# A change to a kernel

A Trainium2 kernel in raw Bass for eight cores. Each change is traced through the code before it is run; then its result is given, and at the end why.

## The inputs

From the reference program:

~~~python
kernel_name = 'mk_lm_tower_d2_tok_ids2048_r4_9e42ef'
~~~

The reference program's inputs, by name, type and shape, before any split over the cores:

~~~text
x: int32 [4, 512]
L0_tok_ts_w: float32 [129]
L0_tok_pos_w: float32 [1023]
L0_attn_wq_a: float32 [384, 512]
L0_attn_q_norm_w: float32 [384]
L0_attn_wq_b: float32 [3072, 384]
L0_attn_wkv_a: float32 [192, 512]
L0_attn_kv_norm_w: float32 [128]
L0_attn_wkv_b: float32 [4096, 128]
L0_attn_wo: float32 [512, 2048]
L0_ffn_w_gate_up: float32 [2816, 512]
L0_ffn_w_down: float32 [512, 1408]
L1_attn_wq: float32 [512, 512]
L1_attn_wk: float32 [512, 256]
L1_attn_wv: float32 [512, 256]
L1_attn_wo: float32 [512, 512]
L1_ffn_c_fc: float32 [512, 2048]
L1_ffn_c_proj: float32 [512, 2048]
~~~

## The kernel

This version passes the check below. Parts that the changes do not touch are left out, as marked.

~~~python
from contextlib import ExitStack
import numpy as np
import concourse.bass as bass
from concourse import mybir
F32 = mybir.dt.float32
F32R = mybir.dt.float32r
BF16 = mybir.dt.bfloat16
I32 = mybir.dt.int32
ALU = mybir.AluOpType
ACT = mybir.ActivationFunctionType
AX = mybir.AxisListType.X
P = 128
NCORES = 8
S = 512
D = 512
TT = S // P
NT = TT
KT = D // P
QT = TT // 2
NH = 16
LORA = 128
QLORA = 384
QK = QLORA // P
ROPE = 64
QKV0 = QLORA + LORA + ROPE
SCALE0 = float(LORA + ROPE) ** -0.5
INTER = 1408
# ... lines 28 to 30 left out
PAIRS, HALVES, HALF = NH // 2, NH, S // 2
# ... lines 32 to 37 left out
MAGIC = 12582912.0
W0_AHEAD = 4
C_ID, C_MASK, C_ROPEK, C_RQ1, C_RK1, C_OWN, C_N = 0, 128, 256, 768, 1024, 1280, 1282
C_ROPEQ, C_ALL = C_N, C_N + 2 * S
def constants(half):
    c = np.zeros((P, C_ALL), np.float32)
    r = np.arange(P)
    c[:, C_ID:C_ID + P] = np.eye(P)
    c[:, C_MASK:C_MASK + P] = np.where(r[None, :] <= r[:, None], 0.0, -1e30)
    pos = np.arange(S, dtype=np.float32)
    inv = (1.0 / 10000.0 ** (np.arange(0, ROPE, 2, dtype=np.float32) / ROPE)).astype(np.float32)
# ... lines 49 to 55 stand in the diff
    ang = (pos[:, None] * inv[None, :]).astype(np.float32)
    cos, sin = np.cos(ang), np.sin(ang)
    t = np.concatenate([np.repeat(cos, 2, 1), np.stack([-sin, sin], -1).reshape(S, HD)], 1)
    t = t.reshape(TT, P, 2 * HD)
    c[:, C_RK1:C_RK1 + TT * 2 * HD] = t.transpose(1, 0, 2).reshape(P, -1)
    t = t[QT * half:QT * (half + 1)] * SCALE1
    c[:, C_RQ1:C_RQ1 + QT * 2 * HD] = t.transpose(1, 0, 2).reshape(P, -1)
    c[:, C_OWN + half] = 1.0
    return c
S_TS, S_QN, S_KV, S_GRP, S_ID32, S_EXT, S_N = 0, 8, 11, 12, 13, 45, 61
def small_rows(ts_w, q_norm_w, kv_norm_w, following):
    c = np.zeros((P, S_N), np.float32)
    r = np.arange(P)
    c[:, S_TS:S_TS + PASSES] = np.repeat(ts_w[:BUCKETS].reshape(PASSES, BPP).T, P // BPP, axis=0)
    c[:, S_QN:S_QN + QK] = q_norm_w.reshape(QK, P).T
    c[:, S_KV] = kv_norm_w
    c[:, S_GRP] = r // 32
    c[:, S_ID32:S_ID32 + 32] = (r[:, None] % 32 == np.arange(32)[None, :])
    c[:, S_EXT:S_EXT + NT * 4] = np.concatenate([following.reshape(NT * 4, 32).T] * 4, 0).view(np.float32)
    return c
def tower_kernel(nc, a, out):
    ctx = ExitStack()
    with ctx:
        def sb(name, shape, dt=F32, c=ctx, side="left"):
            return c.enter_context(nc.sbuf_tensor(name, shape, dt, side=side))
        def sem(name, c=ctx):
            return c.enter_context(nc.semaphore(name))
# ... lines 83 to 88 left out
        PS = ctx.enter_context(nc.psum_tensor("PS", [P, 8, 512], F32))
        H = sb("H", [P, NT, D])
        CST = sb("CST", [P, C_N])
        IDB = sb("IDB", [P, P], BF16)
        MASKB = sb("MASKB", [P, P], BF16)
        STAT = sb("STAT", [P, TT, 6])
        MV = sb("MV", [P, TT, 2])
        NHALF = sb("NHALF", [P, 2 * TT])
# ... lines 97 to 100 left out
        ident = CST[:, C_ID:C_ID + P]
# ... lines 102 to 112 left out
        def barrier(eng, clears=False):
# ... lines 114 to 134 left out
        WQN = sb("WQN", [P, W0_AHEAD, QLORA], F32, arena_l, "right")
# ... lines 136 to 141 left out
        OPS = sb("OPS", [P, NOP, S], F32R, arena_h)
# ... lines 143 to 148 left out
        TRIG = sb("TRIG", [P, 2, S], F32, arena_h)
        PARTS = 2
        SPAN = 4 * S // PARTS
        with ExitStack() as ar:
            XB = sb("XB", [P, S], I32, ar)
            EXTF = sb("EXTF", [P, NT * 4], F32, ar)
            BITS = sb("BITS", [P, 2, 4 * S], I32, ar)
            EXB = sb("EXB", [P, 2, 4 * S], BF16, ar)
            MSK = sb("MSK", [P, PASSES, 4 * S], BF16, ar)
            POSW = sb("POSW", [P, S + D - P], F32, ar)
# ... lines 159 to 164 left out
            SQ = sb("SQ", [P, 2, QLORA + LORA], F32, ar)
# ... lines 166 to 168 left out
            KR = sb("KR", [P, 2, 2, ROPE], F32, ar)
            QL = sb("QL", [P, 2, QLORA], F32, ar)
            CN = sb("CN", [P, 2, LORA], F32, ar)
            KP = sb("KP", [P, 2, 2 * ROPE], F32, ar)
# ... lines 173 to 193 left out
        RAW_Q, RAW_C = PS[:, RAW_BANK, 0:QLORA], PS[:, RAW_BANK, QLORA:QLORA + LORA]
        RAW_K, KP_TURNED = PS[:, ROPE_BANK, 0:ROPE], PS[:, ROPE_BANK, P:2 * P]
        C_TURNED = PS[:, TURN_BANK0, QLORA:QLORA + LORA]
        def part(t, u, x):
# ... lines 198 to 213 left out
        def rope_weights(eng, p):
            eng.dma_start(WR[:, p % 2, :, :], a["wpe"][p].rearrange("(k p) c -> p k c", p=P)).then_inc(wr_loaded[p % 2], 16)
        def split_weights(eng, h):
# ... lines 217 to 222 left out
            eng.tensor_tensor(WL[:, u, :, :], WQ[:, u, :, :], WH[:, u, :, :].bitcast(F32), ALU.subtract)\
               .then_inc(wl_ready, 1)
        def split_rope_weights(eng, p):
# ... lines 226 to 231 left out
            eng.tensor_tensor(WRL[:, u, :, :], WR[:, u, :, :], WRH[:, u, :, :].bitcast(F32), ALU.subtract)\
               .then_inc(rl_ready, 1)
        def e_sync(eng):
# ... lines 235 to 237 left out
            eng.dma_start(POSW[:, :], bass.AP(a["pos_w"].tensor, 0, [[1, P], [1, S + D - P]])).then_inc(s_pos, 16)
# ... lines 239 to 241 left out
            for h in range(NH):
# ... lines 243 to 248 left out
                if h == 8:
# ... lines 250 to 252 left out
                    eng.dma_start(TRIG[:, :, :], a["consts"][:, C_ROPEQ:].rearrange("p (r n) -> p r n", r=2))\
                       .then_inc(trig_loaded, 16)
            eng.wait_ge(trig_loaded, 16)
        def e_pool(eng):
            eng.memset(NHALF[:, :], -0.5).then_inc(s_pre, 1)
            eng.memset(ONES[:, :], 1.0).then_inc(s_pre, 1)
            def value_low(n):
                eng.wait_ge(hi_ready, HIS * (n + 1))
                f = OPS[:, :, n * P:(n + 1) * P]
                eng.tensor_tensor(f[:, VLO, :], CN[:, n % 2, :], f[:, VH, :].bitcast(F32), ALU.subtract).then_inc(vlo_ready, 1)
# ... lines 263 to 265 left out
            def rms(n):
                eng.wait_ge(ssq_ready, 2 * n + 2)
                eng.tensor_scalar(MSQ[:, n, :], SSQ[:, n, :], 1e-6, 1.0, ALU.add, ALU.mult).then_inc(msq_ready, 1)
# ... lines 269 to 286 left out
        def e_act(eng):
            def exponent(n):
                if n >= 2:
                    eng.wait_ge(mask_ready, (n - 1) * PASSES)
                for x in range(PARTS):
                    eng.wait_ge(expo_ready, PARTS * n + x + 1)
                    eng.activation(part(EXB, n % 2, x), part(BITS, n % 2, x), ACT.Relu, bias=-127.0).then_inc(exb_ready, 1)
            def weights(*heads):
                for h in heads:
# ... lines 296 to 299 left out
                    eng.activation(flat(WQKE[:, u, :, :]), PS[:, QK_BANK, 0:QLORA], ACT.Copy).then_inc(wqk_sb, 1)
                    eng.wait_ge(wvo_ps, h + 1)
                    eng.activation(head_out_weights(h), PS[:, VO_BANK, :], ACT.Copy, scale=KVW).then_inc(wvo_sb, 1)
            def xnt(n):
# ... lines 304 to 306 left out
                eng.activation(flat(XNT[:, n % 2, :, :]), PS[:, XT_BANK0, :], ACT.Copy).then_inc(xt_ready, 1)
            def squares(n):
                eng.wait_ge(raw_ps, n + 1)
                eng.activation(SQ[:, n % 2, QLORA:], RAW_C, ACT.Square, scale=LORA ** -0.5,
                               accum_out=SSQ[:, n, 0:1]).then_inc(ssq_ready, 1)
                eng.activation(SQ[:, n % 2, 0:QLORA], RAW_Q, ACT.Square, scale=QLORA ** -0.5,
                               accum_out=SSQ[:, n, 1:2]).then_inc(ssq_ready, 1)
            def latents(n):
# ... lines 315 to 318 left out
                eng.activation(CN[:, n % 2, :], RAW_C, ACT.Copy, scale=RMS[:, n, 0:1]).then_inc(latent_ready, 1)
                eng.activation(QL[:, n % 2, :], RAW_Q, ACT.Copy, scale=RMS[:, n, 1:2]).then_inc(latent_ready, 1)
            def high(n):
                f = OPS[:, :, n * P:(n + 1) * P]
                eng.wait_ge(kt_ps, n + 1)
                eng.activation(f[:, KH, :], KP_TURNED, ACT.Copy).then_inc(hi_ready, 1)
                for k in range(QK):
                    eng.activation(f[:, QH + k, :], PS[:, TURN_BANK0, k * P:(k + 1) * P], ACT.Copy, scale=QNS[:, k:k + 1])\
                       .then_inc(hi_ready, 1)
                eng.activation(f[:, CH_, :], C_TURNED, ACT.Copy, scale=KVW).then_inc(hi_ready, 1)
                eng.activation(f[:, VH, :], CN[:, n % 2, :], ACT.Copy).then_inc(hi_ready, 1)
            eng.dma_start(XB[:, :], a["x"].to_broadcast([P, S])).then_inc(s_ids, 16)
# ... lines 331 to 365 left out
        def e_dve(eng):
            def table_parts():
                k = 0
                for part in range(3):
                    src = TSC if part == 0 else TSR[:, part - 1, :]
                    eng.tensor_copy(TSH[:, part, :], src).then_inc(s_tab, 1)
                    eng.wait_ge(s_tab, k + 1)
                    eng.tensor_copy(TSF[:, part, :], TSH[:, part, :]).then_inc(s_tab, 1)
                    eng.wait_ge(s_tab, k + 2)
                    k += 2
                    if part < 2:
                        eng.tensor_tensor(TSR[:, part, :], src, TSF[:, part, :], ALU.subtract).then_inc(s_tab, 1)
                        k += 1
                        eng.wait_ge(s_tab, k)
                for part in range(3):
                    eng.tensor_tensor(TAB[:, part, :, :], ID32.unsqueeze(1).to_broadcast([P, PASSES, 32]),
                                      TSF[:, part, :].unsqueeze(2).to_broadcast([P, PASSES, 32]), ALU.mult).then_inc(s_tab, 1)
            def expo(n):
                if n >= 2:
                    eng.wait_ge(exb_ready, PARTS * (n - 1))
                for r in range(4):
                    eng.tensor_scalar(BITS[:, n % 2, r * S:(r + 1) * S].bitcast(F32), XB[:, :], EXTF[:, 4 * n + r:4 * n + r + 1],
                                      None, ALU.subtract).then_inc(diff_ready, 1)
                for x in range(PARTS):
                    eng.wait_ge(diff_ready, 4 * n + 4 // PARTS * (x + 1))
                    b = part(BITS, n % 2, x)
                    eng.tensor_scalar(b, b, 1, 24, ALU.logical_shift_left, ALU.logical_shift_right).then_inc(expo_ready, 1)
            def masks(n, q0, q1):
                for q in range(q0, q1):
# ... lines 395 to 398 left out
                    eng.tensor_scalar(MSK[:, q, :], EXB[:, n % 2, :], GRP, float(BPP * q),
                                      ALU.subtract, ALU.is_equal).then_inc(mask_ready, 1)
            def add_pos(n):
# ... lines 402 to 404 left out
                eng.tensor_tensor(H[:, n, :], PS[:, n % 2, :], POSW[:, n * P:n * P + D], ALU.add).then_inc(h_ready, 1)
            def moments(n):
# ... lines 407 to 411 left out
                eng.tensor_scalar(LNS[:, LSQ, n:n + 1], MV[:, n, 1:2], 1e-5, None, ALU.add).then_inc(ln_var_ready, 1)
            def norm(n):
# ... lines 414 to 416 left out
                eng.tensor_scalar(XN[:, n % 2, :], H[:, n, :], MV[:, n, 0:1], LNS[:, LRSTD, n:n + 1], ALU.subtract, ALU.mult)\
                   .then_inc(xn_ready, 1)
            def rope_key(n):
# ... lines 420 to 425 left out
                ropek = CST[:, C_ROPEK + n * 2 * ROPE:C_ROPEK + (n + 1) * 2 * ROPE]
                eng.tensor_tensor(KR[:, u, 0, :], RAW_K, ropek[:, 0:ROPE], ALU.mult).then_inc(kr_done, 1)
                eng.tensor_tensor(KR[:, u, 1, 0:32], RAW_K[:, 32:64], ropek[:, ROPE:ROPE + 32], ALU.mult).then_inc(kr_done, 1)
                eng.tensor_tensor(KR[:, u, 1, 32:64], RAW_K[:, 0:32], ropek[:, ROPE + 32:2 * ROPE], ALU.mult).then_inc(kr_done, 1)
                eng.wait_ge(kr_done, n * 3 + 3)
                for r in range(2):
                    eng.tensor_tensor(KP[:, u, r * ROPE:(r + 1) * ROPE], KR[:, u, 0, :], KR[:, u, 1, :],
                                      ALU.add).then_inc(kp_ready, 1)
            def low(n):
                f = OPS[:, :, n * P:(n + 1) * P]
                eng.wait_ge(hi_ready, HIS * n + 1)
                eng.tensor_tensor(f[:, KLO, :], KP_TURNED, f[:, KH, :].bitcast(F32), ALU.subtract).then_inc(lo_ready, 1)
                eng.wait_ge(hi_ready, HIS * n + QK + 2)
                for k in range(QK):
                    eng.scalar_tensor_tensor(f[:, QLO + k, :], PS[:, TURN_BANK0, k * P:(k + 1) * P], QNS[:, k:k + 1],
                                             f[:, QH + k, :].bitcast(F32), ALU.mult, ALU.subtract).then_inc(lo_ready, 1)
                eng.scalar_tensor_tensor(f[:, CLO, :], C_TURNED, KVW, f[:, CH_, :].bitcast(F32),
                                         ALU.mult, ALU.subtract).then_inc(lo_ready, 1)
# ... lines 444 to 462 left out
            eng.tensor_copy(IDB[:, :], ident).then_inc(s_pre, 1)
# ... lines 464 to 489 left out
        def e_pe(eng):
# ... lines 491 to 503 left out
            def buckets(n, q0, q1):
                for q in range(q0, q1):
# ... lines 506 to 508 left out
                    for part in range(3):
                        for r in range(4):
                            mm = eng.matmul(PS[32 * r:32 * r + 32, n % 2, :], TAB[:, part, q, :],
                                            MSK[:, q, r * S:(r + 1) * S],
                                            start=(q == 0 and part == 0), stop=(q == PASSES - 1 and part == 2))
                    mm.then_inc(mask_used, 1)
            def xt(n):
# ... lines 516 to 520 left out
                for k in range(KT):
                    mm = eng.transpose(PS[:, XT_BANK0, k * P:(k + 1) * P], XN[:, n % 2, k * P:(k + 1) * P], ident)
                mm.then_inc(xt_ps, 1)
            def raw(n, *tiles):
                for k in tiles:
# ... lines 526 to 532 left out
                    eng.matmul(PS[:, RAW_BANK, :], XNT[:, n % 2, k, :], WA[:, k, 0:QLORA + LORA], start=(k == 0), stop=(k == KT - 1))
                    mm = eng.matmul(RAW_K, XNT[:, n % 2, k, :], WA[:, k, QLORA + LORA:], start=(k == 0), stop=(k == KT - 1))
                if k == KT - 1:
                    mm.then_inc(raw_ps, 1)
            def turn(n):
# ... lines 538 to 541 left out
                eng.transpose(KP_TURNED, KP[:, u, :], ident)
                eng.wait_ge(latent_ready, 2 * n + 2)
                eng.transpose(C_TURNED, CN[:, u, :], ident)
                for k in range(QK):
                    mm = eng.transpose(PS[:, TURN_BANK0, k * P:(k + 1) * P], QL[:, u, k * P:(k + 1) * P], ident)
# ... lines 547 to 590 left out
        CUT, RING = INTER // 2, 3
# ... lines 592 to 596 left out
        FW = sb("FW", [P, RING, CUT], F32, arena_q, "right")
# ... lines 598 to 600 left out
        fw_in = [sem("fw_in%d" % i) for i in range(RING)]
# ... lines 602 to 611 left out
        def ring_load(eng, i):
            if i >= RING:
                eng.wait_ge(fw_used, i - RING + 1)
            if i < T1:
                src = a["w_gate_up"].rearrange("(p t) k -> t p k", p=P)[i]
            elif i < NATURAL:
                t, c = divmod(i - T1, 2)
                src = a["w_down"].rearrange("(p t) k -> t p k", p=P)[t][:, c * CUT:(c + 1) * CUT]
            elif i < NATURAL + KT * 4:
                k, c = divmod(i - NATURAL, 4)
                src = a["w1T"][k * P:(k + 1) * P, c * CUT:(c + 1) * CUT]
            else:
                k = i - NATURAL - KT * 4
                src = a["w2T"][k * P:(k + 1) * P, :]
            eng.dma_start(FW[:, i % RING, 0:ring_cols(i)], src).then_inc(fw_in[i % RING], 16)
# ... lines 627 to 641 left out
            else:
                k = i - SUMS // 2
                src = a["c_projT"][k * P:(k + 1) * P, :]
            eng.dma_start(WVO[:, i % SRING, :], src).then_inc(gs_in[i % SRING], 16)
        def sum_act(eng, i):
            w = WVO[:, i % SRING, :]
            eng.wait_ge(gs_in[i % SRING], 16 * (i // SRING + 1))
            eng.activation(w, w, ACT.Abs, accum_out=GABS[:, i:i + 1]).then_inc(gs_used, 1)
        def head_pieces(h):
            if 1 <= h <= SCALE_AT:
                return range(PEAKS * (h - 1), PEAKS * h)
# ... lines 653 to 659 stand in the diff
                   for r in range(2) for c0, c1 in ((0, ROWS1), (ROWS1, ROWS1 + ROWS2))]
            if h == SCALE_AT + 1:
                eng.wait_ge(fw_scale, 2)
                for r in range(2):
                    eng.dma_start(scr[2 * r], FSC[:, r, 0:T1]).then_inc(fw_scr, 16)
                    eng.dma_start(scr[2 * r + 1], FSC[:, r, T1:]).then_inc(fw_scr, 16)
            if h == SCALE_AT + 2:
                eng.wait_ge(fw_scr, 64)
                eng.dma_start(SW[:, :], scale_scr[1:2].to_broadcast([P, ROWS1 + ROWS2])).then_inc(fw_rows, 16)
            if h == NH:
                eng.wait_ge(fw_mul, TURNED)
                eng.dma_start(SW[:, :], scale_scr[0:1].to_broadcast([P, ROWS1 + ROWS2])).then_inc(fw_rows, 16)
        def weight_peak(eng, i):
            eng.wait_ge(fw_in[i % RING], 16 * (i // RING + 1))
            ins = eng.tensor_reduce(FAM[:, i:i + 1], FW[:, i % RING, 0:ring_cols(i)], AX, ALU.max, apply_absolute_value=True)
# ... lines 675 to 690 left out
        def weight_mul(eng, i):
            w = FW[:, i % RING, 0:ring_cols(i)]
            eng.wait_ge(fw_in[i % RING], 16 * (i // RING + 1))
# ... lines 694 to 696 left out
        def weight_round(eng, i):
            eng.wait_ge(fw_mul, i - NATURAL + 1)
            eng.tensor_scalar(piece_rows(i)[1], FW[:, i % RING, 0:ring_cols(i)], MAGIC, MAGIC, ALU.add, ALU.subtract)\
               .then_inc(fw_used, 1)
        def head_muls(h):
            if h < MULS_AT:
                return range(0)
            return range(NATURAL + MULS * (h - MULS_AT), NATURAL + MULS * (h + 1 - MULS_AT))
        def weight_dve(eng, h, j):
            if h < SCALE_AT:
                weight_peak(eng, PEAKS * h + j)
            elif h == SCALE_AT and j == 0:
                weight_scales(eng)
            elif h > MULS_AT and j < MULS:
                weight_round(eng, head_muls(h - 1)[j])
        with ExitStack() as ar:
# ... lines 713 to 724 stand in the diff
            OTL = sb("OTL", [P, 2, S], F32R, ar)
            VOH = sb("VOH", [P, 2, D], F32R, ar)
            VOL = sb("VOL", [P, 2, D], F32R, ar)
        arena_q.close()
        arena_h.close()
        arena_w.close()
        WB = sb("WB", [P, KT, 2 * D])
        WO1 = sb("WO1", [P, KT, D])
        PIECE, PIECES = FF // 2, 4 * KT
        GRING = 3
# ... lines 735 to 753 left out
        def mean_dve(eng):
            eng.wait_ge(mean_ps, 1)
            sums = PS[:, 4, 0:SUMS].rearrange("p (w i) -> p w i", w=2)
            eng.tensor_reduce(WSUM[:, :], sums, AX, ALU.add).then_inc(mean_ready, 1)
# ... lines 758 to 761 left out
        def piece_round(eng, i):
# ... lines 763 to 766 left out
            eng.tensor_scalar(w, w, WSC[:, scale:scale + 1], MAGIC, ALU.mult, ALU.add).then_inc(piece_rounded, 1)
        def piece_cut(eng, i):
            w = GW[:, i % GRING, :]
            eng.wait_ge(piece_rounded, i + 1)
            eng.tensor_scalar(w, w, MAGIC - 1.0, MAGIC + 1.0, ALU.max, ALU.min).then_inc(piece_clipped, 1)
        def piece_out(eng, i):
            if i < PIECES // 2:
                q = CFQ[:, i // 2, (i % 2) * PIECE:(i % 2 + 1) * PIECE]
            else:
                k = 2 * (i - PIECES // 2)
# ... lines 777 to 783 stand in the diff
        ot_ps = sem("ot_ps")
# ... lines 785 to 802 stand in the diff
            return h + 1 + (part or 0)
        def weights_low(eng, h):
            u, (ready, count) = h % 2, vo_at(h)
# ... lines 806 to 811 stand in the diff
                        eng.wait_ge(wqk_out[u], 16 * (NH // 2))
                if h >= 2:
                    eng.wait_ge(wl_ready, h - 1)
                    head_weights(eng, h % 2, h)
                if h % 2 == 0 and h // 2 + 2 < PAIRS:
# ... lines 817 to 828 stand in the diff
                if h < VO_POOL:
                    weights_low(eng, h)
                for i in head_muls(h):
                    weight_mul(eng, i)
                if h + 2 < NH:
                    split_weights(eng, h + 2)
                if h % 2 == 0 and h // 2 + 2 < PAIRS:
                    split_rope_weights(eng, h // 2 + 2)
            for n in range(2):
                rstd_pool(eng, n, MV, f_moments_ready, f_var_ready, f_rstd_ready)
                fx_norm_pool(eng, n)
        def a_dve(eng):
            def query_low(h, u):
                eng.wait_ge(qn_hi, h + 1)
# ... lines 843 to 863 stand in the diff
                eng.tensor_reduce(NMX[:, u, i:i + 1], PS[:, bank, col:col + (i + 1) * P], AX, ALU.max, negate=True)\
                   .then_inc(max_ready, 1)
            def tile_recip(h, u, i):
                eng.wait_ge(p_ready, h * TT + i + 1)
                eng.reciprocal(RSUM[:, u, i:i + 1], SUM[:, u, i:i + 1]).then_inc(rs_ready, 1)
            def turned_low(h, u, i):
                eng.wait_ge(pt_hi, h * 3 + i)
                if i == 1:
                    eng.tensor_tensor(PTL[:, 0, 0:P], PS[:, PTB, 0:P], PTH[:, 0, 0:P].bitcast(F32), ALU.subtract)
                col = P if i == 1 else 0
                eng.tensor_tensor(PTL[:, 0:i + 1, i * P:(i + 1) * P],
                                  PS[:, PTB, col:col + (i + 1) * P].rearrange("p (k q) -> p k q", q=P),
                                  PTH[:, 0:i + 1, i * P:(i + 1) * P].bitcast(F32), ALU.subtract).then_inc(pt_ready, 1)
            def head_out(h, u, part=None):
                q = out_part(part)
                eng.wait_ge(ot_hi, out_count(h, part))
                eng.tensor_tensor(OTL[:, u, q], PS[:, QB, q], OTH[:, u, q].bitcast(F32), ALU.subtract).then_inc(ot_ready, 1)
            rope(0)
            rope_low(0)
            query_low(0, 0)
            rope(1)
            rope_low(1)
            tile_max(0, 0, 0)
            tile_max(0, 0, 1)
            for h in range(NH):
# ... lines 889 to 902 left out
                if h == 0:
                    rope_low(2)
                turned_low(h, u, 1)
                if more:
                    query_low(h + 1, 1 - u)
                if h >= VO_POOL:
                    weights_low(eng, h)
                weight_dve(eng, h, 3)
                turned_low(h, u, 2)
                for j in range(halves_by(h), halves_by(h + 1)):
                    rope(j)
                weight_dve(eng, h, 4)
# ... lines 915 to 925 stand in the diff
            for i in head_muls(NH - 1):
                weight_round(eng, i)
            fx_dve(eng, 0)
        def a_act(eng):
            def query_high(h, u):
                eng.wait_ge(qn_ps, h + 1)
# ... lines 932 to 939 stand in the diff
                    eng.activation(PTH[:, 0, 0:P], PS[:, PTB, 0:P], ACT.Copy)
                col = P if i == 1 else 0
                eng.activation(PTH[:, 0:i + 1, i * P:(i + 1) * P],
                               PS[:, PTB, col:col + (i + 1) * P].rearrange("p (k q) -> p k q", q=P), ACT.Copy).then_inc(pt_hi, 1)
            def tile_exp(h, u, i):
                bank, col = tile_at(u, i)
# ... lines 946 to 952 stand in the diff
            def out_high(h, u, part=None):
                q = out_part(part)
                eng.wait_ge(ot_ps, out_count(h, part))
                eng.activation(OTH[:, u, q], PS[:, QB, q], ACT.Copy).then_inc(ot_hi, 1)
            rope_high(0)
            query_high(0, 0)
            rope_high(1)
            for h in range(NH):
                u, more = h % 2, h + 1 < NH
                tile_exp(h, u, 0)
# ... lines 963 to 966 left out
                tile_exp(h, u, TT - 1)
# ... lines 968 to 980 left out
                for j in range(halves_by(h), halves_by(h + 1)):
# ... lines 982 to 985 left out
        def a_pe(eng):
# ... lines 987 to 993 left out
                    mm = split_product(PS[:, QB, :], (WH[:, u, k, :], WL[:, u, k, :]),
                                       (OPS[:, QH + k, :], OPS[:, QLO + k, :]), k == 0, k == QK - 1)
                mm.then_inc(qn_ps, 1)
            def query_rope(j):
                p, i = divmod(j, 2)
                q = slice(i * HALF, (i + 1) * HALF)
                eng.wait_ge(rl_ready, p + 1)
                for k in range(QK):
                    mm = split_product(rope_psum(j), (WRH[:, p % 2, k, :], WRL[:, p % 2, k, :]),
                                       (OPS[:, QH + k, q], OPS[:, QLO + k, q]), k == 0, k == QK - 1)
# ... lines 1004 to 1010 stand in the diff
                        eng.wait_ge(p_ready, h * TT - 1)
                elif i == 2:
                    if h:
                        eng.wait_ge(p_ready, h * TT)
                else:
                    eng.wait_ge(p_ready, h * TT + 2)
                for r in ((0, 1) if i == 1 else (i,)):
                    w = (r + 1) * P
                    t = slice(r * P, w)
                    bank, col = tile_at(u, r)
                    o = PS[:, bank, col:col + w]
                    split_product(o, (QNH[:, u, t], QNL[:, u, t]), (OPS[:, CH_, 0:w], OPS[:, CLO, 0:w]), True, False)
                    stack = QPS[:, 2 * (p % 2) + e, t]
                    eng.matmul(o, stack, OPS[:, KH, 0:w], start=False, stop=False)
                    eng.matmul(o, stack, OPS[:, KLO, 0:w], start=False, stop=False)
                    mm = eng.matmul(o[:, t], IDB[:, :], MASKB[:, :], start=False, stop=True)
                mm.then_inc(s_ps, 1)
            def turn(h, u, i):
                eng.wait_ge(pn_ready, h * TT + i + 1)
# ... lines 1030 to 1039 stand in the diff
                eng.wait_ge(pt_ready, h * 3 + (1 if part == 0 else 3))
                eng.wait_ge(qp_prod, ROTATIONS * halves_by(h + 1))
                tiles = range(tokens.stop // P)
                for k in tiles:
                    q = slice(max(tokens.start, k * P), tokens.stop)
                    mm = split_product(PS[:, QB, q], (OPS[:, VH, k * P:(k + 1) * P], OPS[:, VLO, k * P:(k + 1) * P]),
                                       (PTH[:, k, q], PTL[:, k, q]), k == 0, k == tiles[-1])
                mm.then_inc(ot_ps, 1)
            def project(h, u, tiles, part=None):
                eng.wait_ge(ot_ready, out_count(h, part))
                eng.wait_ge(*vo_at(h))
                for t in tiles:
                    q = slice(t * P, (t + 1) * P)
# ... lines 1053 to 1061 left out
            for h in range(NH):
# ... lines 1063 to 1075 left out
                for j in range(halves_by(h), halves_by(h + 1)):
                    eng.wait_ge(qn_ready, h + 2)
# ... lines 1078 to 1091 left out
        KT1 = sb("KT1", [P, KVH, S], F32R)
        VB = sb("VB", [P, TT, KVH, HD + 1], F32)
        BXT = sb("BXT", [P, TT, KT, P], F32)
# ... lines 1095 to 1131 left out
        def rstd_pool(eng, n, moments, s_moments, s_v, s_rstd, rows=(LSQ, LRSTD, LNM)):
            sq, rs, nm = (LNS[:, r, n:n + 1] for r in rows)
            eng.wait_ge(s_moments, 2 * n + 2)
            eng.tensor_scalar(sq, moments[:, n, 1:2], 1e-5, 1.0, ALU.add, ALU.mult).then_inc(s_v, 1)
# ... lines 1136 to 1142 left out
        def attention_residual(eng, t):
            eng.wait_ge(w_done, t + 1)
            eng.tensor_tensor(H[:, t, :], PS[:, t, :], H[:, t, :], ALU.add).then_inc(res_done, 1)
            eng.wait_ge(res_done, t + 1)
            moments_dve(eng, t, H, STAT, MV, f_moments_ready)
        def fx_norm_pool(eng, n):
            eng.wait_ge(f_rstd_ready, n + 1)
            eng.tensor_scalar(FXN[:, n, :], H[:, n, :], LNS[:, LNM, n:n + 1], LNS[:, LRSTD, n:n + 1], ALU.add, ALU.mult)\
               .then_inc(f_normed, 1)
        def fx_round_pool(eng, n):
            eng.wait_ge(f_step_ready, 2 * n + 2)
            eng.tensor_scalar(FXN[:, n, :], FXN[:, n, :], LNS[:, LRX, n:n + 1], MAGIC, ALU.mult, ALU.add).then_inc(f_rounded, 1)
        def fx_act(eng, n):
            eng.wait_ge(f_turned_ps, n + 1)
            eng.activation(flat(FXT[:, n, :, :]), PS[:, 0, :], ACT.Copy, bias=-MAGIC).then_inc(f_turned, 1)
# ... lines 1158 to 1164 left out
        def fx_pe(eng, n):
# ... lines 1166 to 1168 left out
            for k in range(KT):
                mm = eng.transpose(PS[:, 0, k * P:(k + 1) * P], FXN[:, n, k * P:(k + 1) * P], ident)
# ... lines 1171 to 1188 left out
        def key_low_dve(eng, n):
            eng.wait_ge(k_high, n + 1)
            k = STKK[:, :, :, :].rearrange("p h (x y) d -> p h x y d", y=2)
            for x in range(2):
                eng.tensor_tensor(k[:, :, x, 1, :], KS[:, :].rearrange("p (h d) -> p h d", d=HD),
                                  k[:, :, x, 0, :].bitcast(F32), ALU.subtract).then_inc(k_low, 1)
        def own_tokens_dve(eng):
            own, other = CST[:, C_OWN:C_OWN + 1], CST[:, C_OWN + 1:C_OWN + 2]
            eng.wait_ge(k_turned, NT)
            eng.tensor_scalar(QXT[:, :, :, :], BXT[:, QT:, :, :], other, None, ALU.mult).then_inc(q_own_ready, 1)
            eng.wait_ge(q_own_ready, 1)
            eng.scalar_tensor_tensor(QXT[:, :, :, :], BXT[:, 0:QT, :, :], own, QXT[:, :, :, :], ALU.mult, ALU.add)\
               .then_inc(q_own_ready, 1)
        def key_sum_pool(eng, n):
# ... lines 1203 to 1205 left out
            eng.tensor_tensor(KS[:, :], KA[:, :], KB[:, :], ALU.add).then_inc(k_rotated, 1)
        def key_norm_pool(eng, n):
# ... lines 1208 to 1210 left out
            eng.tensor_scalar(BXN[:, n % 2, :], H[:, n, :], LNS[:, KNM, n:n + 1], LNS[:, KRSTD, n:n + 1],
                              ALU.add, ALU.mult).then_inc(k_normed, 1)
        def key_inputs_act(eng, n):
            eng.wait_ge(k_turned_ps, n + 1)
            eng.activation(flat(BXT[:, n, :, :]), PS[:, KEY_BANK[n], :], ACT.Copy).then_inc(k_turned, 1)
        def key_values_act(eng, n):
            eng.wait_ge(k_rotations, 3 * n + 3)
            eng.activation(VB[:, n, :, 0:HD], PS[:, KEY_BANK[n], KC:].rearrange("p (h d) -> p h d", d=HD), ACT.Copy).then_inc(k_values_ready, 1)
        def key_high_act(eng, n):
# ... lines 1220 to 1224 left out
            eng.activation(k[:, :, :, 0, :], src.unsqueeze(2).to_broadcast([P, KVH, 2, HD]), ACT.Copy).then_inc(k_high, 1)
        def key_turned_act(eng, n):
            for c in range(KVH // 4):
                eng.wait_ge(k_stack_ps, 2 * n + c + 1)
                eng.activation(KT1[:, 4 * c:4 * c + 4, n * P:(n + 1) * P],
                               PS[:, KTB[c], :].rearrange("p (g q) -> p g q", q=P), ACT.Copy).then_inc(k_stacked, 1)
        def key_inputs_pe(eng, n):
# ... lines 1232 to 1237 left out
            for k in range(KT):
                mm = eng.transpose(PS[:, KEY_BANK[n], k * P:(k + 1) * P], BXN[:, n % 2, k * P:(k + 1) * P], ident)
# ... lines 1240 to 1247 left out
        def key_turn_pe(eng, n):
# ... lines 1249 to 1252 left out
            for c in range(KVH // 4):
                for k in range(4):
                    mm = eng.transpose(PS[:, KTB[c], k * P:(k + 1) * P],
                                       STKK[:, 4 * c + k, :, :].rearrange("p x d -> p (x d)").bitcast(F32), ident)
# ... lines 1257 to 1268 left out
        def f_dve(eng):
# ... lines 1270 to 1281 left out
            def hidden(n, u):
# ... lines 1283 to 1293 left out
                eng.tensor_scalar(HR[:, u, :], HM[:, u, :], FS[:, u, V_RH:V_RH + 1], MAGIC, ALU.mult, ALU.add)\
                   .then_inc(f_hidden_rounded, 1)
            def residual(n, u):
# ... lines 1297 to 1300 left out
                eng.tensor_tensor(H[:, n, :], H[:, n, :], FO[:, :], ALU.add).then_inc(f_out_added, 1)
# ... lines 1302 to 1363 left out
        def f_act(eng):
# ... lines 1365 to 1371 left out
            def hidden_turned(n, u, *pieces):
                if n >= 2:
                    eng.wait_ge(f_down_ps, n - 1)
                for c in pieces:
                    k0, k1 = 4 * c, min(4 * c + 4, IT)
                    eng.wait_ge(f_hidden_ps, HTURNS * n + c + 1)
                    eng.activation(flat(HT[:, u, k0:k1, :]), PS[:, HT_BANK[c], 0:(k1 - k0) * P], ACT.Copy, bias=-MAGIC)\
# ... lines 1379 to 1408 left out
        def f_pe(eng):
# ... lines 1410 to 1422 left out
            def turn(n, u, *pieces):
# ... lines 1424 to 1426 left out
                for c in pieces:
# ... lines 1428 to 1431 left out
                    for k in range(4 * c, min(4 * c + 4, IT)):
                        mm = eng.transpose(PS[:, HT_BANK[c], k % 4 * P:(k % 4 + 1) * P], HR[:, u, k * P:(k + 1) * P], ident)
# ... lines 1434 to 1476 left out
        with ExitStack() as ar:
# ... lines 1478 to 1482 left out
            PE1 = sb("PE1", [P, 3, 2, S], F32, ar)
            PT1 = sb("PT1", [P, 3, 2, S], F32, ar)
# ... lines 1485 to 1509 left out
        def b_dve(eng):
# ... lines 1511 to 1524 left out
            def query_sum(t):
                eng.wait_ge(b_rotations, 3 * t + 3)
                eng.tensor_tensor(RS[:, t, :], RA, RB, ALU.add).then_inc(b_rotated, 1)
            def low(t, g):
                eng.wait_ge(b_high, 2 * t + g + 1)
                h = slice(g * NH // 2, (g + 1) * NH // 2)
                r = RS[:, t, :].rearrange("p (h d) -> p h d", d=HD)[:, h, :]
                eng.tensor_tensor(STK[:, h, 2:4, :], r.unsqueeze(2).to_broadcast([P, NH // 2, 2, HD]),
                                  STK[:, h, 0:2, :].bitcast(F32), ALU.subtract).then_inc(b_low, 1)
            def own_rows():
                eng.wait_ge(own_rows_ready, 1)
                eng.scalar_tensor_tensor(HP, H[:, QT:, :], CST[:, C_OWN + 1:C_OWN + 2], HP, ALU.mult, ALU.add)\
# ... lines 1537 to 1581 left out
        def b_act(eng):
            def high(t, g):
# ... lines 1584 to 1586 left out
                h = slice(g * NH // 2, (g + 1) * NH // 2)
                r = RS[:, t, :].rearrange("p (h d) -> p h d", d=HD)[:, h, :]
                eng.activation(STK[:, h, 0:2, :], r.unsqueeze(2).to_broadcast([P, NH // 2, 2, HD]), ACT.Copy).then_inc(b_high, 1)
            def stacks(t, g):
                for c in range(QCHUNKS // 2 * g, QCHUNKS // 2 * (g + 1)):
                    i = QCHUNKS * t + c
                    eng.wait_ge(b_stack_ps, i + 1)
                    eng.activation(QT1[:, 4 * c:4 * c + 4, t * P:(t + 1) * P],
                                   PS[:, 5 + i % 3, :].rearrange("p (g q) -> p g q", q=P), ACT.Copy).then_inc(b_stacked, 1)
            key_inputs_act(eng, 3)
            eng.activation(HP, H[:, 0:QT, :], ACT.Copy, scale=CST[:, C_OWN:C_OWN + 1]).then_inc(own_rows_ready, 1)
# ... lines 1598 to 1611 left out
            def exps(m):
# ... lines 1613 to 1615 left out
                for r in range(2):
                    eng.activation(PE1[:, m % 3, r, :], PS[:, 2 * (m % 2) + r, :], ACT.Exp,
                                   bias=NM1[:, m % 3, r:r + 1]).then_inc(b_exp_ready, 1)
            def turned(m):
# ... lines 1620 to 1622 left out
                eng.activation(PT1[:, m % 3, 1, :], PS[:, 5, :], ACT.Copy).then_inc(b_turned1, 1)
# ... lines 1624 to 1630 left out
            for t in range(QT):
                eng.wait_ge(b_out_ps, t + 1)
                eng.activation(flat(AOT[:, t % 2, :, :]), PS[:, 4 + t, :], ACT.Copy).then_inc(b_out_turned, 1)
# ... lines 1634 to 1638 left out
        def b_pe(eng):
            def stacks(t):
                for c in range(QCHUNKS):
# ... lines 1642 to 1646 left out
                    for k in range(4):
                        mm = eng.transpose(PS[:, 5 + i % 3, k * P:(k + 1) * P],
                                           STK[:, 4 * c + k, :, :].rearrange("p x d -> p (x d)").bitcast(F32), ident)
# ... lines 1650 to 1674 left out
            def turn(m):
# ... lines 1676 to 1679 left out
                for r in range(2):
                    for c in range(TT):
                        mm = eng.transpose(PS[:, 4 + r, c * P:(c + 1) * P], PE1[:, m % 3, r, c * P:(c + 1) * P], ident)
                mm.then_inc(b_turned_ps, 1)
            def values(m):
# ... lines 1685 to 1689 left out
                for r in range(2):
                    for c in range(TT):
                        mm = eng.matmul(PS[:, 6 + m % 2, r * (HD + 1):(r + 1) * (HD + 1)],
                                        PT1[:, m % 3, r, c * P:(c + 1) * P], VB[:, c, hp, :],
                                        start=(c == 0), stop=(c == TT - 1))
# ... lines 1695 to 1702 left out
            for t in range(QT):
                eng.wait_ge(b_out_ready, UN - 1 + t)
                for k in range(KT):
                    mm = eng.transpose(PS[:, 4 + t, k * P:(k + 1) * P], AO[:, t, k * P:(k + 1) * P], ident)
# ... lines 1707 to 1734 left out
        def g_dve(eng):
            def residual(t):
                eng.wait_ge(b_project_ps, t + 1)
                eng.tensor_tensor(prow(t), PS[:, OUT_BANK[t], :], prow(t), ALU.add).then_inc(b_residual_added, 1)
# ... lines 1739 to 1741 left out
            def norm(n):
                eng.wait_ge(g_rstd_ready, n + 1)
                eng.tensor_scalar(GXN[:, n, :], prow(n), GMV[:, n, 0:1], LNS[:, LRSTD, n:n + 1],
                                  ALU.subtract, ALU.mult).then_inc(g_normed, 1)
            def low(n):
                eng.wait_ge(g_high, n + 1)
                eng.tensor_tensor(GXL[:, n, :], PS[:, XT_BANK[n], :], GXH[:, n, :].bitcast(F32), ALU.subtract).then_inc(g_low, 1)
# ... lines 1749 to 1754 left out
            def rounded(n, c):
                eng.wait_ge(g_square_ready, CHUNKS * n + c + 1)
                q = slice(c * 512, (c + 1) * 512)
                eng.tensor_scalar(GQ[:, n, q], GR1[:, n, q], MAGIC, MAGIC, ALU.add, ALU.subtract).then_inc(g_steps_ready, 1)
# ... lines 1759 to 1762 left out
            def fin(n):
                eng.wait_ge(g_scale_parts, 4 * n + 4)
                eng.wait_ge(g_down_ps, n + 1)
                eng.scalar_tensor_tensor(prow(n), PS[:, PROJ_BANK[n], :], GV[:, n, G_ST:G_ST + 1], prow(n), ALU.mult, ALU.add)\
# ... lines 1767 to 1809 left out
        def g_act(eng):
            def high(n):
                eng.wait_ge(g_turned_ps, n + 1)
                eng.activation(GXH[:, n, :], PS[:, XT_BANK[n], :], ACT.Copy).then_inc(g_high, 1)
# ... lines 1814 to 1821 left out
            def turned(c):
                eng.wait_ge(g_steps_ps, c + 1)
                dst, src = turned_copy(0, c)
                eng.activation(dst, src, ACT.Copy).then_inc(g_steps_turned[0], 1)
# ... lines 1826 to 1844 left out
        def g_pe(eng):
            def xt(n):
                eng.wait_ge(g_normed, n + 1)
                for k in range(KT):
                    mm = eng.transpose(PS[:, XT_BANK[n], k * P:(k + 1) * P], GXN[:, n, k * P:(k + 1) * P], ident)
# ... lines 1850 to 1959 left out
NAMES = {"L0_attn_wq_b": "wq_b", "L0_attn_wkv_b": "wkv_b", "L0_ffn_w_gate_up": "w_gate_up"}
def layouts(inputs):
    g = {v: np.ascontiguousarray(inputs[k]) for k, v in NAMES.items()}
    x = np.asarray(inputs["x"])
    def columns_reversed(w):
        return np.ascontiguousarray(np.asarray(w)[:, ::-1])
    def rows_reversed(w):
        return np.ascontiguousarray(np.asarray(w)[::-1])
    small = [np.asarray(inputs[k]) for k in ("L0_tok_ts_w", "L0_attn_q_norm_w", "L0_attn_kv_norm_w")]
    g["pos_w"] = rows_reversed(inputs["L0_tok_pos_w"])
# ... lines 1970 to 1976 stand in the diff
    g["wqkv"] = rows_reversed(np.concatenate([inputs["L1_attn_wq"], inputs["L1_attn_wk"], inputs["L1_attn_wv"]], 1))
    g["wo1"] = columns_reversed(inputs["L1_attn_wo"])
    g["c_fc"] = rows_reversed(inputs["L1_ffn_c_fc"])
    g["c_projT"] = columns_reversed(np.asarray(inputs["L1_ffn_c_proj"]).T)
    cores = []
    for core in range(NCORES):
        own = dict(g)
        seq = x[core // 2]
        own["consts"] = constants(core % 2)
        own["x"] = np.ascontiguousarray(seq[None, ::-1])
        own["small"] = small_rows(*small, np.concatenate([seq[1:], seq[-1:]]))
        cores.append(own)
    return cores
def kernel(**inputs):
# ... lines 1991 to 2001 left out
    rows = np.concatenate([r.results[c]["out_0"][:, ::-1] for c in range(NCORES)], 0)
    return rows.reshape(NCORES // 2, S, D)
~~~

## The check

Each version is built for the chip and then run in the instruction-level simulator with its race detector on. The run must end, and the outputs must be finite and agree with the reference within bounds. A version can fail by a data race, a semaphore race, a deadlock, NaN or inf, wrong values, a read of memory that it has not written, or a refusal by the build. The simulator fills memory that was never written with NaN and refuses most reads of bytes that still belong to an earlier tile.

## Change 1, to the kernel above

~~~diff
--- before.py
+++ after.py
@@ -49,7 +49,7 @@
     ang = (pos[:, None] * inv[None, :]).astype(np.float32)
     cos, sin = np.cos(ang), np.sin(ang)
     c[:, C_ROPEQ:C_ROPEQ + S] = np.concatenate([cos] * 4, 1).T
-    c[:, C_ROPEQ + S:C_ALL] = np.concatenate([sin, -sin] * 2, 1).T
+    c[:, C_ROPEQ + S:C_ALL] = np.concatenate([sin, sin, -sin, -sin], 1).T
     k = np.concatenate([cos, cos, -sin, sin], 1).reshape(TT, P, 2 * ROPE)
     c[:, C_ROPEK:C_ROPEK + TT * 2 * ROPE] = k.transpose(1, 0, 2).reshape(P, -1)
     inv = (1.0 / 10000.0 ** (np.arange(0, HD, 2, dtype=np.float32) / HD)).astype(np.float32)
@@ -653,7 +653,8 @@
             return head_muls(h - 1)
         def weight_sync(eng, h):
             for i in head_pieces(h):
-                ring_load(eng, i)
+                if i >= RING:
+                    ring_load(eng, i)
             for i in head_sums(h - 1):
                 sum_load(eng, i)
             scr = [scale_scr[r:r + 1, c0:c1].rearrange("o (p t) -> (o p) t", p=P)
@@ -713,12 +714,13 @@
             QNH = sb("QNH", [P, 2, S], F32R, ar)
             QNL = sb("QNL", [P, 2, S], F32R, ar)
             QPC = sb("QPC", [P, HALF], F32, ar)
-            QPF = sb("QPF", [P, HALF], F32, ar)
+            QPF = sb("QPF", [P, 2, HALF], F32R, ar)
+            QPH = sb("QPH", [P, 2, HALF], F32R, ar)
             QPS = sb("QPS", [P, 4, S], F32R, ar)
             NMX = sb("NMX", [P, 2, TT], F32, ar)
             SUM = sb("SUM", [P, 2, TT], F32, ar)
             RSUM = sb("RSUM", [P, 2, TT], F32, ar)
-            PR = sb("PR", [P, TT, S], F32, ar)
+            PR = sb("PR", [P, TT * (TT + 1) // 2 * P], F32, ar)
             PTH = sb("PTH", [P, TT, S], F32R, ar)
             PTL = sb("PTL", [P, TT, S], F32R, ar)
             OTH = sb("OTH", [P, 2, S], F32R, ar)
@@ -777,7 +779,7 @@
                 q = flat(CPQ[:, k:k + 2, :])
             eng.wait_ge(piece_clipped, i + 1)
             eng.activation(q, GW[:, i % GRING, :], ACT.Copy, bias=-MAGIC).then_inc(piece_used, 1)
-        qn_hi = sem("qn_hi"); qp_prod = sem("qp_prod"); qp_sum = sem("qp_sum"); qp_hi = sem("qp_hi")
+        qn_hi = sem("qn_hi"); qp_prod = sem("qp_prod"); qp_sum = sem("qp_sum"); qp_hi = sem("qp_hi"); qp_low = sem("qp_low")
         qn_ready = sem("qn_ready"); qp_ready = sem("qp_ready")
         s_ps = sem("s_ps"); max_ready = sem("max_ready"); p_ready = sem("p_ready"); rs_ready = sem("rs_ready")
         pn_ready = sem("pn_ready"); pt_ps = sem("pt_ps"); pt_hi = sem("pt_hi"); pt_ready = sem("pt_ready")
@@ -785,18 +787,28 @@
         ot_ready = sem("ot_ready"); ot_hi = sem("ot_hi"); vo_hi = sem("vo_hi")
         vo_ready = [sem("vo_ready_pool"), sem("vo_ready_vector")]; w_done = sem("w_done"); res_done = sem("res_done")
         SB, PTB, QB = 4, 6, 7
-        HALF_AHEAD, ROTATIONS = 3, 5
+        HALF_AHEAD, ROTATIONS, MOVES = 3, 3, 8
         def tile_at(u, i):
             return (SB + 1 - u, 0) if i == 2 else (SB + u, P if i == 1 else 0)
         def rope_psum(j):
             return PS[:, 1 + j if j < HALF_AHEAD else QB, 0:HALF]
         def halves_by(h):
             return min(HALVES, HALF_AHEAD + h)
-        def rope_stack(j, e):
+        def probs(i):
+            return PR[:, i * (i + 1) // 2 * P:(i + 1) * (i + 2) // 2 * P]
+        def rope_move(eng, j):
             p, i = divmod(j, 2)
-            return QPS[:, 2 * (p % 2) + e, i * HALF:(i + 1) * HALF]
-        def rows_of(e):
-            return slice(e * ROPE, (e + 1) * ROPE)
+            eng.wait_ge(qp_low, j + 1)
+            if p >= 2:
+                eng.wait_ge(s_ps, 3 * (2 * p - 2))
+            for y, part in enumerate((QPH, QPF)):
+                for e in range(2):
+                    for x in range(2):
+                        to, r = y * ROPE + x * ROPE // 2, x * ROPE + e * ROPE // 2
+                        eng.dma_start(QPS[to:to + ROPE // 2, 2 * (p % 2) + e, i * HALF:(i + 1) * HALF].bitcast(F32),
+                                      part[r:r + ROPE // 2, j % 2, :].bitcast(F32)).then_inc(qp_ready, 16)
+        def rope_ready(eng, halves):
+            eng.wait_ge(qp_ready, 16 * MOVES * halves)
         def out_part(part):
             return slice(0, S) if part is None else slice(part * HALF, (part + 1) * HALF)
         def out_count(h, part):
@@ -806,6 +818,10 @@
             eng.wait_ge(vo_hi, h + 1)
             eng.tensor_tensor(VOL[:, u, :], head_out_weights(h), VOH[:, u, :].bitcast(F32), ALU.subtract).then_inc(ready, 1)
         def a_sync(eng):
+            for i in range(RING):
+                ring_load(eng, i)
+            for j in range(HALF_AHEAD - 1):
+                rope_move(eng, j)
             for h in range(NH):
                 if h == 2:
                     for u in range(2):
@@ -817,12 +833,13 @@
                     eng.wait_ge(rl_ready, h // 2 + 1)
                     rope_weights(eng, h // 2 + 2)
                 weight_sync(eng, h)
+                if HALF_AHEAD - 1 <= h + 1 < HALVES:
+                    rope_move(eng, h + 1)
             weight_sync(eng, NH)
         def a_pool(eng):
             def normalise(h, u, i):
                 eng.wait_ge(rs_ready, h * TT + i + 1)
-                eng.tensor_scalar(PR[:, i, 0:(i + 1) * P], PR[:, i, 0:(i + 1) * P], RSUM[:, u, i:i + 1],
-                                  1.0, ALU.mult, ALU.mult).then_inc(pn_ready, 1)
+                eng.tensor_scalar(probs(i), probs(i), RSUM[:, u, i:i + 1], 1.0, ALU.mult, ALU.mult).then_inc(pn_ready, 1)
             for h in range(NH):
                 for i in range(TT):
                     normalise(h, h % 2, i)
@@ -843,21 +860,22 @@
                 eng.tensor_tensor(QNL[:, u, :], PS[:, QB, :], QNH[:, u, :].bitcast(F32), ALU.subtract).then_inc(qn_ready, 1)
             def rope(j):
                 q = slice((j % 2) * HALF, (j % 2 + 1) * HALF)
+                full = QPF[:, j % 2, :].bitcast(F32)
                 eng.wait_ge(qp_ps, j + 1)
                 if j:
-                    eng.wait_ge(qp_ready, 2 * j)
+                    eng.wait_ge(qp_sum, j)
+                if j >= 2:
+                    rope_ready(eng, j - 1)
                 eng.tensor_tensor(QPC[:, :], rope_psum(j), TRIG[:, 0, q], ALU.mult).then_inc(qp_prod, 1)
-                for r in range(0, P, ROPE // 2):
-                    other = r ^ (ROPE // 2)
-                    eng.tensor_tensor(QPF[other:other + ROPE // 2, :], rope_psum(j)[r:r + ROPE // 2, :],
-                                      TRIG[r:r + ROPE // 2, 1, q], ALU.mult).then_inc(qp_prod, 1)
+                for r in (0, ROPE):
+                    eng.tensor_tensor(full[ROPE - r:2 * ROPE - r, :], rope_psum(j)[r:r + ROPE, :],
+                                      TRIG[r:r + ROPE, 1, q], ALU.mult).then_inc(qp_prod, 1)
                 eng.wait_ge(qp_prod, ROTATIONS * (j + 1))
-                eng.tensor_tensor(QPF[:, :], QPF[:, :], QPC[:, :], ALU.add).then_inc(qp_sum, 1)
+                eng.tensor_tensor(full, full, QPC[:, :], ALU.add).then_inc(qp_sum, 1)
             def rope_low(j):
-                eng.wait_ge(qp_hi, 2 * j + 2)
-                for e in range(2):
-                    eng.tensor_tensor(rope_stack(j, e)[rows_of(1 - e), :], QPF[rows_of(e), :],
-                                      rope_stack(j, e)[rows_of(e), :].bitcast(F32), ALU.subtract).then_inc(qp_ready, 1)
+                eng.wait_ge(qp_hi, j + 1)
+                eng.tensor_tensor(QPF[:, j % 2, :], QPF[:, j % 2, :].bitcast(F32), QPH[:, j % 2, :].bitcast(F32),
+                                  ALU.subtract).then_inc(qp_low, 1)
             def tile_max(h, u, i):
                 bank, col = tile_at(u, i)
                 eng.wait_ge(s_ps, h * 3 + max(i, 1))
@@ -915,11 +933,11 @@
                 if not more:
                     head_out(h, u, 0)
                 turned_low(h, u, 3)
-                for j in range(halves_by(h), halves_by(h + 1)):
-                    rope_low(j)
                 if more:
                     tile_max(h + 1, 1 - u, 0)
                     tile_max(h + 1, 1 - u, 1)
+                for j in range(halves_by(h), halves_by(h + 1)):
+                    rope_low(j)
             for t in range(2):
                 attention_residual(eng, t)
             head_out(NH - 1, 1, 1)
@@ -932,8 +950,9 @@
                 eng.activation(QNH[:, u, :], PS[:, QB, :], ACT.Copy).then_inc(qn_hi, 1)
             def rope_high(j):
                 eng.wait_ge(qp_sum, j + 1)
-                for e in range(2):
-                    eng.activation(rope_stack(j, e)[rows_of(e), :], QPF[rows_of(e), :], ACT.Copy).then_inc(qp_hi, 1)
+                if j >= 2:
+                    rope_ready(eng, j - 1)
+                eng.activation(QPH[:, j % 2, :], QPF[:, j % 2, :].bitcast(F32), ACT.Copy).then_inc(qp_hi, 1)
             def turned_high(h, u, i):
                 eng.wait_ge(pt_ps, h * 3 + i)
                 if i == 1:
@@ -946,7 +965,7 @@
                 if i == 0 and h:
                     eng.wait_ge(pt_ps, h * 3)
                 eng.wait_ge(max_ready, h * TT + max(i, 1) + 1)
-                eng.activation(PR[:, i, 0:(i + 1) * P], PS[:, bank, col:col + (i + 1) * P], ACT.Exp,
+                eng.activation(probs(i), PS[:, bank, col:col + (i + 1) * P], ACT.Exp,
                                bias=NMX[:, u, i:i + 1], accum_out=SUM[:, u, i:i + 1]).then_inc(p_ready, 1)
             def weights_high(h, u):
                 eng.activation(VOH[:, u, :], head_out_weights(h), ACT.Copy).then_inc(vo_hi, 1)
@@ -1004,7 +1023,7 @@
                 mm.then_inc(qp_ps, 1)
             def scores(h, u, i):
                 p, e = divmod(h, 2)
-                eng.wait_ge(qp_ready, 2 * (2 * p + (1 if i == 1 else 2)))
+                rope_ready(eng, 2 * p + (1 if i == 1 else 2))
                 if i == 1:
                     eng.wait_ge(qn_ready, h + 1)
                     if h:
@@ -1030,10 +1049,10 @@
                 if 3 * h + i > 1:
                     eng.wait_ge(pt_ready, h * 3 + i - 1)
                 if i == 1:
-                    eng.transpose(PS[:, PTB, 0:P], PR[:, 0, 0:P], ident)
+                    eng.transpose(PS[:, PTB, 0:P], probs(0), ident)
                 col = P if i == 1 else 0
                 for k in range(i + 1):
-                    mm = eng.transpose(PS[:, PTB, col + k * P:col + (k + 1) * P], PR[:, i, k * P:(k + 1) * P], ident)
+                    mm = eng.transpose(PS[:, PTB, col + k * P:col + (k + 1) * P], probs(i)[:, k * P:(k + 1) * P], ident)
                 mm.then_inc(pt_ps, 1)
             def values(h, part=None):
                 tokens = out_part(part)
@@ -1970,7 +1989,8 @@
     g["woT"] = columns_reversed(np.asarray(inputs["L0_attn_wo"]).T)
     g["waT"] = rows_reversed(np.concatenate([inputs["L0_attn_wq_a"], inputs["L0_attn_wkv_a"]], 0).T)
     wpe = np.asarray(inputs["L0_attn_wq_b"]).reshape(NH, LORA + ROPE, QLORA)[:, LORA:]
-    g["wpe"] = np.ascontiguousarray(wpe.reshape(NH // 2, 2 * ROPE, QLORA).transpose(0, 2, 1))
+    wpe = wpe.reshape(NH // 2, 2, 2, ROPE // 2, QLORA).transpose(0, 4, 2, 1, 3)
+    g["wpe"] = np.ascontiguousarray(wpe.reshape(NH // 2, QLORA, 2 * ROPE))
     g["w1T"] = rows_reversed(np.asarray(inputs["L0_ffn_w_gate_up"]).T)
     g["w_down"] = rows_reversed(inputs["L0_ffn_w_down"])
     g["w2T"] = columns_reversed(np.asarray(inputs["L0_ffn_w_down"]).T)
~~~

### Trace

1. The diff, in order.
- `constants`: the second TRIG row block becomes sin, sin, -sin, -sin in groups of 32.
- `weight_sync`: pieces below RING are skipped, and `a_sync` loads pieces 0 to 2 at its start.
- Arena: QPF becomes [P, 2, HALF] F32R, QPH is new, and PR is packed as a triangle.
- Semaphores: `qp_low` is new. ROTATIONS goes 5 to 3, and MOVES = 8.
- `rope_stack` and `rows_of` go. `probs`, `rope_move` and `rope_ready` arrive. `qp_ready` is now incremented by DMAs only.
- `a_sync`: moves 0 and 1 at the front, then move h+1 at the end of each head from h = 1.
- Pool, ACT and PE use `probs(i)`.
- `rope`, `rope_low`, `rope_high` and `scores` have new waits. `rope_low` goes after two `tile_max` calls.
- `wpe`: columns are reordered.

2. Layout. `wpe` becomes (pair, QLORA, x, e, r), so column = 64x + 32e + r. TRIG[:, 1] is sin on rows 0 to 63 (x = 0) and -sin on rows 64 to 127. `rope` with r = 0 writes full[64:128] = psum[0:64]·sin. With r = 64 it writes full[0:64] = psum[64:128]·(-sin). That is x1 gaining x0·sin and x0 losing x1·sin, the same rotation as before. The cos block is four equal copies and needs no change.

3. Move indices. For y, e, x: destination row 64y + 32x, source row 64x + 32e. Head e thus receives x = 0 at rows 0 to 31 and x = 1 at rows 32 to 63 from QPH (high), and the low parts at rows 64 to 127. All 128 rows of a stack are written. The key operand KP holds the same 64 rows twice, so it does not matter which 64 rows hold the high part. Closed by `KP[:, u, r * ROPE:(r + 1) * ROPE]` for r in 0, 1.

4. Space. QPF grows from 1024 to 2048 B, QPH adds 2048 B, and PR falls from 4·512·4 = 8192 to 10·128·4 = 5120 B. Net: +1024 + 2048 - 3072 = 0. `probs(0)` is 0:128, `probs(1)` 128:384, `probs(2)` 384:768, `probs(3)` 768:1280; they are disjoint and end exactly at the row's end.

5. Operands. The rotation has one PSUM and one SBUF input on the same partitions, 64 lanes starting at 0 or 64. The sum's two SBUF inputs both start at partition 0, as do those of `rope_low`. The DMAs go SBUF to SBUF with float32 on both sides, so no cast is asked of the sync queue. Legal on these rules.

6. Do the early ring loads break a count? Pieces 0 to 2 load once at the front, and `if i >= RING` drops the second load. The per-slot counts of `fw_in` stay at 16 per trip. Closed.

7. Deadlock? Moves 0 and 1 need `qp_low` 1 and 2, given by `rope_low(0)` and `rope_low(1)` in the vector prologue. Those depend on `qp_hi` and `qp_sum`, not on any move. Vector head h runs `rope(h + 3)`, which needs moves 0 to h+1. Move h+1 is at the end of sync head h. The ring loads of sync head h (1 ≤ h ≤ SCALE_AT) wait for peaks up to PEAKS·h - 3, all from vector heads below h. Move 3 needs `rope_low(3)`, behind `tile_max(1, ...)`, whose scores need only `rope_ready(1)`. No cycle shows; the left-out parts of the head loops could not be checked.

8. QPS reuse. Move 4 (p = 2) overwrites slot pair 0 after `s_ps` ≥ 3·2 = 6, meaning heads 0 and 1 are scored. Move 14 (p = 7) waits for 36, meaning heads 0 to 11, which includes pair 5, the previous owner. Closed by `eng.wait_ge(s_ps, 3 * (2 * p - 2))`.

9. Can a `qp_ready` wait be met by the wrong DMAs? Each move issues eight DMAs with `.then_inc(qp_ready, 16)`, 128 per half. Waits are `eng.wait_ge(qp_ready, 16 * MOVES * halves)`. A wait for 128 means half 0 only if no DMA of half 1 can have incremented before half 0's eight DMAs have landed.
Move 1 waits for `qp_low` ≥ 2 and nothing else, since p = 0. Following that back: `rope_low(1)` waits for `qp_hi` ≥ 2. `rope_high(1)` waits for `qp_sum` ≥ 2 and skips `rope_ready` because j < 2. `rope(1)` waits for `qp_ps` ≥ 2 and `qp_sum` ≥ 1 and skips `rope_ready` too. Nothing there waits for move 0 to complete, so sixteen DMAs can be in flight on one semaphore.

10. Who waits meanwhile? PE at `scores(0, 0, 1)` runs `rope_ready(eng, 1)`, value 128. Seven DMAs of half 0 plus one of half 1 reach 128, and so do mixtures of single engine increments. PE then reads `QPS[:, 0, t]` while one 32-row block may be unwritten. The vector engine's `rope(2)` and ACT's `rope_high(2)` also wait for 128 before overwriting QPF slot 0 and QPH slot 0, which half 0's DMAs read.

11. Does the shared sync queue order them? The Trainium skill, on DMA queues and completion order, says completion is not FIFO per issuing engine. It also says two DMAs in flight on one semaphore can let an earlier count pass before the earlier data landed. Issue order therefore does not close this.

12. Middle and last trips. `rope(j)` and `rope_high(j)` wait for halves 0 to j-2 only, so move j can be issued with move j-1 outstanding as far as these lines show. For j = 4 that leaves move 3 in flight. `scores(4, 0, 1)` waits for 128·5 = 640, which covers halves 0 to 4; move 5 may already be contributing. The last wait, 128·16 = 2048, is the total and is sound. The weak waits are those below the total issued so far, starting with 128.

13. The waits with a full count are fine in contrast: `fw_scr` 64 is the whole sum, and `fw_in`, `wr_loaded` and `gs_in` are split per slot. `qp_ready` alone has overlapping batches and intermediate thresholds.

14. Weighing. Rotation, moves, packing, space and visible progress hold. The fault is `qp_ready`: the first wait for 128 can be met by increments of half 0 or half 1, with no order between them. The data hazards on QPS, QPF and QPH follow from that same wait. The forecast is a semaphore race, first at the wait for 128.

Verdict before the run: it fails with a semaphore race (chance of passing: 14 in 100).

### Result

The version failed with a semaphore race.

~~~text
SemaphoreRace: PE (I-4263) waits for semaphore $186 qp_ready >= 128, which can be met by SP (I-200) (incremented it to 16), SP (I-201) (incremented it to 32), SP (I-202) (incremented it to 48), SP (I-203) (incremented it to 64), SP (I-204) (incremented it to 80), SP (I-205) (incremented it to 96), SP (I-206) (incremented it to 112), SP (I-207) (incremented it to 128) and also by SP (I-203) (incremented it to 64), SP (I-204) (incremented it to 80), SP (I-205) (incremented it to 96), SP (I-206) (incremented it to 112), SP (I-207) (incremented it to 128), SP (I-209) (incremented it to 144), SP (I-210) (incremented it to 160), SP (I-211) (incremented it to 176): on hardware the wait may pass after either.
~~~

## Trying a fix

Step 9 found it: PE's wait for qp_ready >= 128 can count SP I-200 to I-207, or I-203 to I-207 with I-209 to I-211 of move 1. Each move must start after its predecessor's eight completions; gating rope_move cures every qp_ready threshold, including step 12's.

~~~diff
--- before.py
+++ after.py
@@ -800,4 +800,6 @@
             p, i = divmod(j, 2)
             eng.wait_ge(qp_low, j + 1)
+            if j:
+                rope_ready(eng, j)
             if p >= 2:
                 eng.wait_ge(s_ps, 3 * (2 * p - 2))
~~~

Before move j, SP waits for 128 * j, exactly what moves 0 to j-1 supply, so later increments follow all those that any smaller threshold counts. The wait needs only DMAs that SP has already issued, so it adds no cycle, and it takes no space or semaphore. The remaining risk is a second fault in the head loops, whose lines are partly left out, or in values that the race hid. Chance of passing: 85 in 100.

The patched version passed the check.

The run confirms, in the simulator (the patched version was not run on a chip), that the gate in `rope_move` cures the race and that progress holds. It orders more than needed. "Each move must start after its predecessor's eight completions" is false as a necessity: one semaphore for each parity of j would serve, with each reader waiting on every parity it needs, as `rope(j)` already waits for move j-2. The overlap of moves j-1 and j, which use different `QPF` and `QPH` slots, is given up.

## Why change 1 failed

The deciding rule is that, among DMAs on one semaphore, an increment a wait did not count is safe only when it is ordered after the wait, or after the increments that the wait counted. The Trainium skill on DMA gives the hardware side: completion is not FIFO per issuing engine, and two DMAs sharing a semaphore can pass an earlier count early. A chip could read stale `QPS` rows (not run). In the printed lines of the first kernel `qp_ready` came only from the vector engine's `rope_low`, with no DMA behind it.

The trace in hindsight. Step 9 decided it, step 10 named the reported wait, and step 11 refused issue order as an answer. Recounting gives 128 per half, 640 for `scores(4, 0, 1)`, 2048 in all, a zero net change in bytes, and 36 for move 14. Step 7 understated one dependence: `tile_max(1, ...)` waits for `s_ps` ≥ 4, which includes head 0's later scores, and those need `rope_ready(2)`, not only `rope_ready(1)`. Moves 0 and 1 are issued at the front, so this adds no cycle. Step 7 also rested partly on left-out head loops. The word "alone" in step 13 was not provable, since other semaphore uses are left out. The patched version settles, for the simulator, the doubts on rotation, row layout, packing and progress, since it keeps all of these and only adds a wait. The stale reads of step 10 and the middle-trip overlap of step 12 were not shown by the message.

To carry over. When in-order engine increments are replaced by batches of DMAs on one semaphore, check for each wait whether a later batch can be issued before the awaited one has landed. The next batch may be ordered after the wait itself, or the issuer may wait for the earlier total before the next batch, or each in-flight slot gets a semaphore, which needs, besides, a completion wait before that slot's next batch.
